# A change to a kernel

A Trainium2 kernel in raw Bass for eight cores. Each change is traced through the code before it is run; then its result is given, and at the end why.

## The inputs

From the reference program:

~~~python
kernel_name = 'mk_seq_preln_d1_jaxref_1024_80472a'
def setup_inputs(seed: int = 0):
    np.random.seed(seed)
    _w = jnp.asarray
    def _L0_attn_setup():
        import jax, jax.numpy as jnp
        import numpy as np
        B, S, D, H, DH, FF = (4, 4096, 1024, 16, 64, 4096)
        EPS = 1e-06
        def _layer_norm(x, g, b):
            m = jnp.mean(x, axis=-1, keepdims=True)
            v = jnp.mean(jnp.square(x - m), axis=-1, keepdims=True)
            return (x - m) * jax.lax.rsqrt(v + 1e-05) * g + b
        key = jax.random.key(seed)
        ks = jax.random.split(key, 8)
        s = 0.02
        return {'src': jax.random.normal(ks[0], (B, S, D), dtype=jnp.float32), 'Wq': jax.random.normal(ks[1], (D, H * DH), dtype=jnp.float32) * s, 'bq': jnp.zeros((H * DH,), jnp.float32), 'Wk': jax.random.normal(ks[2], (D, H * DH), dtype=jnp.float32) * s, 'bk': jnp.zeros((H * DH,), jnp.float32), 'Wv': jax.random.normal(ks[3], (D, H * DH), dtype=jnp.float32) * s, 'bv': jnp.zeros((H * DH,), jnp.float32), 'Wo': jax.random.normal(ks[4], (H * DH, D), dtype=jnp.float32) * s, 'bo': jnp.zeros((D,), jnp.float32), 'W1': jax.random.normal(ks[5], (D, FF), dtype=jnp.float32) * s, 'b1': jnp.zeros((FF,), jnp.float32), 'W2': jax.random.normal(ks[6], (FF, D), dtype=jnp.float32) * s, 'b2': jnp.zeros((D,), jnp.float32), 'g1': jnp.ones((D,), jnp.float32), 'be1': jnp.zeros((D,), jnp.float32), 'g2': jnp.ones((D,), jnp.float32), 'be2': jnp.zeros((D,), jnp.float32)}
    _L0_attn_in = _L0_attn_setup()
    def _L0_ffn_setup():
        import jax, jax.numpy as jnp
        import numpy as np
        R = 64
        key = jax.random.key(seed)
        k1, k2, k3 = jax.random.split(key, 3)
        B, S, D_IN, D_OUT = (8, 4096, 1024, 1024)
        x = jax.random.normal(k1, (B, S, D_IN), dtype=jnp.float32)
        weight = jax.random.normal(k2, (D_OUT, D_IN), dtype=jnp.float32) * (1.0 / np.sqrt(D_IN))
        disha = jax.random.normal(k3, (R, D_OUT), dtype=jnp.float32) * 0.01
        return {'x': x, 'weight': weight, 'disha': disha}
    _L0_ffn_in = _L0_ffn_setup()
    _d = {
        "L0_attn_src": _L0_attn_in["src"],
        "L0_attn_Wq": _L0_attn_in["Wq"],
        "L0_attn_bq": _L0_attn_in["bq"],
        "L0_attn_Wk": _L0_attn_in["Wk"],
        "L0_attn_bk": _L0_attn_in["bk"],
        "L0_attn_Wv": _L0_attn_in["Wv"],
        "L0_attn_bv": _L0_attn_in["bv"],
        "L0_attn_Wo": _L0_attn_in["Wo"],
        "L0_attn_bo": _L0_attn_in["bo"],
        "L0_attn_W1": _L0_attn_in["W1"],
        "L0_attn_b1": _L0_attn_in["b1"],
        "L0_attn_W2": _L0_attn_in["W2"],
        "L0_attn_b2": _L0_attn_in["b2"],
        "L0_attn_g1": _L0_attn_in["g1"],
        "L0_attn_be1": _L0_attn_in["be1"],
        "L0_attn_g2": _L0_attn_in["g2"],
        "L0_attn_be2": _L0_attn_in["be2"],
        "L0_ffn_weight": _L0_ffn_in["weight"],
        "L0_ffn_disha": _L0_ffn_in["disha"],
    }
    _x0 = _d["L0_attn_src"]
    _d["L0_attn_src"] = jax.random.normal(jax.random.fold_in(jax.random.key(seed), 1), (8, 4096, 1024), dtype=_x0.dtype)
    del _x0
    return _d
~~~

## The kernel

This version passes the check below. Parts that the changes do not touch are left out, as marked.

~~~python
import contextlib
import numpy as np
import ml_dtypes
import concourse.bass as bass
import concourse.mybir as mybir
from concourse.bass_utils import run_bass_kernel_spmd
F32 = mybir.dt.float32
BF16 = mybir.dt.bfloat16
U8 = mybir.dt.uint8
AF = mybir.ActivationFunctionType
ALU = mybir.AluOpType
S, D, P, T, H, DH, FF = 4096, 1024, 128, 32, 16, 64, 4096
NCH = D // P
NFCH = FF // P
NSUP = T // 2
NG = T // 4
HALF = 512
EPS_LN = 1e-5
EPS_Z = 1e-6
BF = np.dtype(ml_dtypes.bfloat16)
def build_nc():
    nc = bass.Bass("TRN2", target_bir_lowering=False, dynamic_dma_scratch_size=2048)
    x_d = nc.dram_tensor("x", [S, D], F32, kind="ExternalInput").ap()
    wq_d = nc.dram_tensor("Wq", [D, D], F32, kind="ExternalInput").ap()
    wk_d = nc.dram_tensor("Wk", [D, D], F32, kind="ExternalInput").ap()
    wv_d = nc.dram_tensor("Wv", [D, D], F32, kind="ExternalInput").ap()
    wo_d = nc.dram_tensor("Wo", [D, D], F32, kind="ExternalInput").ap()
    w1_d = nc.dram_tensor("W1", [D, FF], F32, kind="ExternalInput").ap()
    w2_d = nc.dram_tensor("W2", [FF, D], F32, kind="ExternalInput").ap()
    wf_d = nc.dram_tensor("WfT", [D, D], F32, kind="ExternalInput").ap()
    dsh_d = nc.dram_tensor("disha2", [P, D], F32, kind="ExternalInput").ap()
    bqc_d = nc.dram_tensor("bqc", [P, NCH], F32, kind="ExternalInput").ap()
    bvc_d = nc.dram_tensor("bvc", [P, NCH], F32, kind="ExternalInput").ap()
    b1_d = nc.dram_tensor("b1c", [P, NFCH], F32, kind="ExternalInput").ap()
    bkb_d = nc.dram_tensor("bkr", [P, D], F32, kind="ExternalInput").ap()
    bob_d = nc.dram_tensor("bor", [P, D], F32, kind="ExternalInput").ap()
    b2b_d = nc.dram_tensor("b2r", [P, D], F32, kind="ExternalInput").ap()
    g1_d = nc.dram_tensor("g1r", [P, D], F32, kind="ExternalInput").ap()
    be1_d = nc.dram_tensor("be1r", [P, D], F32, kind="ExternalInput").ap()
    g2_d = nc.dram_tensor("g2r", [P, D], F32, kind="ExternalInput").ap()
    be2_d = nc.dram_tensor("be2r", [P, D], F32, kind="ExternalInput").ap()
    idb_d = nc.dram_tensor("identb", [P, P], BF16, kind="ExternalInput").ap()
    one_d = nc.dram_tensor("onesb", [P, P], BF16, kind="ExternalInput").ap()
    out_d = nc.dram_tensor("out", [S, D], F32, kind="ExternalOutput").ap()
    qt_d = nc.dram_tensor("qt_s", [NSUP, P, 2, NCH, P], BF16, kind="Internal").ap()
    xb_d = nc.dram_tensor("xb_s", [T, P, D], F32, kind="Internal").ap()
    ARENA = 227072
    es = contextlib.ExitStack()
    with es:
        arena = es.enter_context(nc.sbuf_tensor("arena", [P, ARENA], U8))
        av = arena.ap()
        def VF(off, n):
            return av[:, off:off + 4 * n].bitcast(F32)
        def VB(off, n):
            return av[:, off:off + 2 * n].bitcast(BF16)
        def chunks(v):
            return v.rearrange("p (c s) -> p c s", c=NCH)
        w2_v = [VB(2048 * c, D) for c in range(NFCH)]
        REG = [65536 + 16384 * r for r in range(6)]
# ... lines 60 to 62 left out
        wk_v = chunks(VB(REG[1], NCH * D))
        wv_v = chunks(VB(REG[4], NCH * D))
        wq_v = chunks(VB(REG[5], NCH * D))
        wo_v = chunks(VB(REG[2], NCH * D))
        W = 163840
        srcT = [chunks(VB(REG[3], NCH * 512)), chunks(VB(REG[3] + 8192, NCH * 512)),
                chunks(VB(W + 53248, NCH * 512))]
        xbuf = [VF(W, D), VF(W + 4096, D)]
        zf = VF(W + 8192, D)
        kacc = VF(W + 12288, D)
        xbst = VF(W + 16384, D)
        be2b = VF(W + 20480, D)
        kbf = [VB(W + 24576, D), VB(W + 26624, D)]
        vbf = [VB(W + 28672, D), VB(W + 30720, D)]
        srcbf = [VB(W + 32768, D), VB(W + 34816, D)]
        kahi, kalo = srcbf
        qst = [VB(W + 36864 + 4096 * h, 2 * D).rearrange("p (u c s) -> p u c s", u=4, c=4)
               for h in range(2)]
        zq = [VB(2048 * 31, 512), VB(2048 * 31 + 1024, 512)]
        bk1b = VF(W + 45056, D)
        eq = [VB(W + 49152, 512), VB(W + 50176, 512)]
        ebf = VB(W + 51200, D)
        slot = [VF(W + 4096 * k, D) for k in range(6)]
        g1b, be1b = VF(W + 24576, D), VF(W + 28672, D)
        bob = VB(W + 57344, D)
        nb = VB(W + 34816, D)
        g2b = VF(W + 36864, D)
        dsh2 = g2b
        x1T = [chunks(VB(W + 45056, NCH * 256)), chunks(VB(W + 40960, NCH * 256))]
# ... lines 92 to 99 left out
        onesb = VB(o + 256, P)
        b1c = VF(o + 512, NFCH)
        mrc = VF(o + 640, 2 * T).rearrange("p (k t) -> p k t", k=2)
        m0c, r0c = VF(o + 640, T), VF(o + 768, T)
        nm0c = VF(o + 896, T)
        bqc, bq1c = VF(o + 1024, NCH), VF(o + 1056, NCH)
        bvc, kscol = VF(o + 1088, NCH), VF(o + 1120, NCH)
        bnst = [VF(o + 1152 + 48 * k, 12).rearrange("p (k n) -> p k n", k=2) for k in range(6)]
# ... lines 108 to 117 left out
        psY = es.enter_context(nc.psum_tensor("psY", [P, 2048], F32))
        psH = es.enter_context(nc.psum_tensor("psH", [P, 1024], F32))
        psS = es.enter_context(nc.psum_tensor("psS", [P, 1024], F32))
        psK, psV = psY[:, 0:1024], psY[:, 1024:2048]
# ... lines 122 to 124 left out
        sbf = [psS.ap().bitcast(BF16)[:, 1024 * k:1024 * (k + 1)] for k in range(2)]
        psT = sbf[1]
        ps_ks = sbank[1][:, 0:NCH]
        def sema(name):
            return es.enter_context(nc.semaphore(name))
        s_id, s_const, s_rows = sema("id_in"), sema("const_in"), sema("rows_in")
        s_wk, s_wv, s_wq, s_wo = sema("wk_in"), sema("wv_in"), sema("wq_in"), sema("wo_in")
        s_w2, s_w1 = sema("w2_in"), [sema("w1_in%d" % j) for j in range(4)]
        s_x = [sema("x_in0"), sema("x_in1")]
        s_xbst = sema("xb_out")
        s_qst, s_q = [sema("qt_out0"), sema("qt_out1")], sema("qt_in")
        s_q1, s_g1, s_g2, s_bo, s_b2 = (sema("qt1_in"), sema("g1_in"), sema("g2_in"),
                                        sema("bo_in"), sema("b2_in"))
        s_xs, s_xb = [sema("xs_in0"), sema("xs_in1")], sema("xb_in")
        s_wf, s_dsh = [sema("wf_in0"), sema("wf_in1")], sema("dsh_in")
        s_out = [sema("out0"), sema("out1")]
        a_mem, a_bn, a_var, a_ln, a_rstd = (sema("a_mem"), sema("a_bn"), sema("a_var"),
                                            sema("a_ln"), sema("a_rstd"))
        a_src, a_tr, a_ev, a_k, a_v, a_z = (sema("a_src"), sema("a_tr"), sema("a_ev"),
                                            sema("a_k"), sema("a_v"), sema("a_z"))
        a_ke, a_kb, a_vb, a_kv, a_ks, a_xb = (sema("a_ke"), sema("a_kb"), sema("a_vb"),
                                              sema("a_kv"), sema("a_ks"), sema("a_xb"))
# ... lines 147 to 166 left out
        def home(j, sub):
            return slot[2 * (j % 3) + sub]
        def side(j):
            return slot[2 * ((j + 2) % 3) + 1]
        def ring(j, k):
            return slot[2 * (j % 3) + 1][:, HALF * (k % 2):HALF * (k % 2 + 1)]
        def qbuf(j):
            return qs1 if j == 1 else qs
        q_last = [sbank[0], ybank[2], sbank[0], ybank[3]]
        def q_bank(n):
            return sbank[0] if n < NCH * (NG - 2) else q_last[n % 4]
        def sync_a(sy):
            sy.dma_start(identb[:, :], idb_d).then_inc(s_id, 16)
            for t in range(T):
                if t >= 2:
                    sy.wait_ge(a_xb, t - 1)
                    sy.dma_start(xb_d[t - 2], xbst[:, :]).then_inc(s_xbst, 16)
                    sy.wait_ge(a_src, t - 1)
                sy.dma_start(xbuf[t % 2][:, :], x_d[t * P:(t + 1) * P, :]).then_inc(s_x[t % 2], 16)
                if t == 1:
                    for dst, src in [(bqc, bqc_d), (bk1b, bkb_d)]:
                        sy.dma_start(dst[:, :], src).then_inc(s_const, 16)
                    for dst, src in [(be2b, be2_d), (onesb, one_d), (b1c, b1_d), (bvc, bvc_d)]:
                        sy.dma_start(dst[:, :], src).then_inc(s_rows, 16)
            for t in (T - 2, T - 1):
                sy.wait_ge(a_xb, t + 1)
                sy.dma_start(xb_d[t], xbst[:, :]).then_inc(s_xbst, 16)
        def pool_a(gp):
            def x_be2(t):
                gp.wait_ge(s_x[t % 2], 16 * (t // 2 + 1))
                if t >= 1:
                    gp.wait_ge(s_xbst, 16 * t)
                else:
                    gp.wait_ge(s_rows, 64)
                gp.tensor_tensor(xbst[:, :], xbuf[t % 2][:, :], be2b[:, :], ALU.add).then_inc(a_xb, 1)
            def k_sum(t):
                gp.wait_ge(a_kb, t + 1)
                if t == 0:
                    gp.tensor_copy(kacc[:, :], kbf[0][:, :]).then_inc(a_ks, 1)
                else:
                    gp.wait_ge(a_ks, t)
                    gp.tensor_tensor(kacc[:, :], kacc[:, :], kbf[t % 2][:, :],
                                     ALU.add).then_inc(a_ks, 1)
            for w in range(NCH):
                gp.dma_start(wk_v[:, w, :], wk_d[w * P:(w + 1) * P, :]).then_inc(s_wk, 16)
            for w in range(NCH):
                gp.dma_start(wv_v[:, w, :], wv_d[w * P:(w + 1) * P, :]).then_inc(s_wv, 16)
            for w in range(NCH):
                gp.dma_start(wq_v[:, w, :], wq_d[w * P:(w + 1) * P, :]).then_inc(s_wq, 16)
            x_be2(0)
            x_be2(1)
            for t in range(T):
                if t + 2 < T:
                    x_be2(t + 2)
                k_sum(t)
                if t < NFCH - 1:
                    gp.dma_start(w2_v[t][:, :], w2_d[t * P:(t + 1) * P, :]).then_inc(s_w2, 16)
                if t < NCH:
                    gp.dma_start(wo_v[:, t, :], wo_d[t * P:(t + 1) * P, :]).then_inc(s_wo, 16)
                elif t < 2 * NCH:
                    w = t - NCH
                    gp.dma_start(w1_v[0][:, w, :],
                                 w1_d[w * P:(w + 1) * P, 0:D]).then_inc(s_w1[0], 16)
        def q_exp(sc, n):
            c = n % NCH
            sc.wait_ge(a_q, n + 1)
            if n >= 2:
                sc.wait_ge(a_qt, n - 1)
            sc.activation(eq[n % 2][:, :], q_bank(n), AF.Exp, bias=bqc[:, c:c + 1])
            sc.activation(zq[n % 2][:, :], q_bank(n), AF.Identity,
                          bias=bq1c[:, c:c + 1]).then_inc(a_qe, 1)
        def q_store(eng, g, h):
            eng.wait_ge(a_qt, NCH * g + 4 * (h + 1))
            for u in range(2):
                eng.dma_start(qt_d[2 * g + u][:, :, 4 * h:4 * h + 4, :],
                              qst[h][:, 2 * u:2 * u + 2, :, :]).then_inc(s_qst[h], 16)
        def act_a(sc):
            def rstd(t):
                sc.wait_ge(a_var, t + 1)
                sc.activation(r0c[:, t:t + 1], r0c[:, t:t + 1], AF.Ln, bias=EPS_LN).then_inc(a_ln, 1)
                sc.wait_ge(a_ln, t + 1)
                sc.activation(r0c[:, t:t + 1], r0c[:, t:t + 1], AF.Exp,
                              scale=-0.5).then_inc(a_rstd, 1)
            def k_exp(t):
                sc.wait_ge(a_z, t + 1)
                if t >= 1:
                    sc.wait_ge(a_kb, t)
                sc.activation(ebf[:, :], zf[:, :], AF.Exp, bias=-1.0).then_inc(a_ke, 1)
            def v_out(t):
                sc.wait_ge(a_v, t + 1)
                if t >= 2:
                    sc.wait_ge(a_kv, t - 1)
                sc.activation(vbf[t % 2][:, :], psV, AF.Copy).then_inc(a_vb, 1)
            def evac(t):
                g, lo = t // 4, (t % 4) * P
                sc.wait_ge(a_tr, t + 1)
                if g >= 3:
                    sc.wait_ge(a_q, NCH * (g - 2))
                sc.activation(srcT[g % 3][:, :, lo:lo + P], chunks(psT), AF.Copy).then_inc(a_ev, 1)
            sc.wait_ge(a_mem, 3)
            rstd(0)
            rstd(1)
            evac(0)
            for t in range(T):
                if t + 1 < T:
                    evac(t + 1)
                if t + 2 < T:
                    rstd(t + 2)
                if 7 <= t < T - 4 and t % 4 == 3:
                    q_store(sc, t // 4 - 1, 0)
                if t >= 9 and t % 4 == 1:
                    q_store(sc, t // 4 - 2, 1)
                if t == 4:
                    sc.wait_ge(a_mem, 6)
                k_exp(t)
                if 4 <= t < T - 4:
                    q_exp(sc, 2 * (t - 4))
                v_out(t)
                if 4 <= t < T - 4:
                    q_exp(sc, 2 * (t - 4) + 1)
        def q_out(v, n):
            g, c = n // NCH, n % NCH
            v.wait_ge(a_qe, n + 1)
            if c % 4 == 0 and g >= 1:
                v.wait_ge(s_qst[c // 4], 32 * g)
            v.scalar_tensor_tensor(qst[c // 4][:, :, c % 4, :],
                                   eq[n % 2][:, :].rearrange("p (u s) -> p u s", u=4), 1.0,
                                   zq[n % 2][:, :].rearrange("p (u s) -> p u s", u=4),
                                   ALU.min, ALU.max).then_inc(a_qt, 1)
        def dve_a(v):
            def stats(t):
                p = t % 2
                v.wait_ge(s_x[p], 16 * (t // 2 + 1))
                if t >= 2:
                    v.wait_ge(a_var, t - 1)
                v.bn_stats(bnst[p][:, 0, :], xbuf[p][:, 0:512])
                v.bn_stats(bnst[p][:, 1, :], xbuf[p][:, 512:1024]).then_inc(a_bn, 1)
                v.wait_ge(a_bn, t + 1)
                v.bn_aggr(mrc[:, :, t], bnst[p][:, :, :]).then_inc(a_var, 1)
            def norm(t):
                if t >= 2:
                    v.wait_ge(a_tr, t - 1)
                v.wait_ge(a_rstd, t + 1)
                v.tensor_scalar(srcbf[t % 2][:, :], xbuf[t % 2][:, :], m0c[:, t:t + 1],
                                r0c[:, t:t + 1], ALU.subtract, ALU.mult).then_inc(a_src, 1)
            def k_in(t):
                v.wait_ge(a_k, t + 1)
                if t >= 1:
                    v.wait_ge(a_kb, t)
                else:
                    v.wait_ge(a_mem, 6)
                v.tensor_tensor(zf[:, :], psK, bk1b[:, :], ALU.add).then_inc(a_z, 1)
            def k_out(t):
                v.wait_ge(a_ke, t + 1)
                if t >= 2:
                    v.wait_ge(a_kv, t - 1)
                    v.wait_ge(a_ks, t - 1)
                v.scalar_tensor_tensor(kbf[t % 2][:, :], ebf[:, :], 1.0, zf[:, :], ALU.min,
                                       ALU.max).then_inc(a_kb, 1)
            v.memset(ec[:, 0:1], EPS_LN).then_inc(a_mem, 1)
            v.memset(km1[:, 0:1], -1.0).then_inc(a_mem, 1)
            v.memset(kez[:, 0:1], EPS_Z).then_inc(a_mem, 1)
            v.memset(mhc[:, 0:1], -0.5).then_inc(a_mem, 1)
            stats(0)
            stats(1)
            norm(0)
            norm(1)
            v.wait_ge(s_const, 32)
            v.tensor_scalar(bk1b[:, :], bk1b[:, :], 1.0, None, ALU.add).then_inc(a_mem, 1)
            v.tensor_scalar(bq1c[:, :], bqc[:, :], 1.0, None, ALU.add).then_inc(a_mem, 1)
            stats(2)
            for t in range(T):
                if t + 2 < T:
                    norm(t + 2)
                k_in(t)
                k_out(t)
                if 4 <= t < T - 4:
                    q_out(v, 2 * (t - 4))
                if t + 3 < T:
                    stats(t + 3)
                if 4 <= t < T - 4:
                    q_out(v, 2 * (t - 4) + 1)
        def q_proj(te, n):
            g, c = n // NCH, n % NCH
            if n < NCH * (NG - 2):
                if n >= 1:
                    te.wait_ge(a_qe, n)
            elif n % 2 == 0:
                te.wait_ge(a_qe, n - 1 if n > NCH * (NG - 2) else n)
            elif n < NCH * (NG - 2) + 4:
                te.wait_ge(a_vb, T)
            else:
                te.wait_ge(a_qe, n - 3)
            for w in range(NCH):
                ii = te.matmul(q_bank(n), wq_v[:, w, c * P:(c + 1) * P], srcT[g % 3][:, w, :],
                               start=(w == 0), stop=(w == NCH - 1))
            ii.then_inc(a_q, 1)
        def kv_sum(te, t):
            te.wait_ge(a_kb, t + 1)
            te.wait_ge(a_vb, t + 1)
            for c in range(NCH):
                ii = te.matmul(psH[:, c * P:(c + 1) * P], vbf[t % 2][:, c * P:(c + 1) * P],
                               kbf[t % 2][:, c * P:(c + 1) * P],
                               start=(t == 0 and c in (0, 4)), stop=(t == T - 1 and c in (3, 7)))
            ii.then_inc(a_kv, 1)
        def pe_a(te):
            def src_tr(t):
                te.wait_ge(a_src, t + 1)
                if t >= 1:
                    te.wait_ge(a_ev, t)
                else:
                    te.wait_ge(s_id, 16)
                for c in range(NCH):
                    ii = te.transpose(psT[:, c * P:(c + 1) * P],
                                      srcbf[t % 2][:, c * P:(c + 1) * P], identb[:, :])
                ii.then_inc(a_tr, 1)
            def proj(t, ps, wgt, done):
                lo = (t % 4) * P
                for w in range(NCH):
                    for nh in range(2):
                        ii = te.matmul(ps[:, nh * 512:(nh + 1) * 512],
                                       srcT[(t // 4) % 3][:, w, lo:lo + P],
                                       wgt[:, w, nh * 512:(nh + 1) * 512],
                                       start=(w == 0), stop=(w == NCH - 1))
                ii.then_inc(done, 1)
            src_tr(0)
            for t in range(T):
                if t + 1 < T:
                    src_tr(t + 1)
                te.wait_ge(a_ev, t + 1)
                if t == 0:
                    te.wait_ge(s_wk, 16 * NCH)
                else:
                    te.wait_ge(a_z, t)
                proj(t, psK, wk_v, a_k)
                if t == 4:
                    te.wait_ge(s_wq, 16 * NCH)
                if 4 <= t < T - 4:
                    q_proj(te, 2 * (t - 4))
                if t == 0:
                    te.wait_ge(s_wv, 16 * NCH)
                else:
                    te.wait_ge(a_vb, t)
                proj(t, psV, wv_v, a_v)
                if 4 <= t < T - 4:
                    q_proj(te, 2 * (t - 4) + 1)
                if t >= 1:
                    kv_sum(te, t - 1)
        def x_in(sy, j, sub):
            sy.dma_start(home(j, sub)[:, :], x_d[(2 * j + sub) * P:(2 * j + sub + 1) * P, :]
                         ).then_inc(s_xs[sub], 16)
        def src_norm(sc, j, sub):
            t = 2 * j + sub
            sc.wait_ge(s_xs[sub], 16 * (j + 1))
            sc.activation(home(j, sub)[:, :], home(j, sub)[:, :], AF.Identity,
                          bias=nm0c[:, t:t + 1], scale=r0c[:, t:t + 1]).then_inc(b_src, 1)
        def bo_add(gp, j, sub):
            gp.wait_ge(b_src, 2 * j + sub + 1)
            gp.tensor_tensor(home(j, sub)[:, :], home(j, sub)[:, :], bob[:, :],
                             ALU.add).then_inc(b_bo, 1)
        def attn(te, j, sub, nh, bank):
            for c in range(NCH):
                ii = te.matmul(bank, qbuf(j)[:, sub, c, :],
                               m_v[:, c, nh * HALF:(nh + 1) * HALF], start=(c == 0),
                               stop=(c == NCH - 1))
            ii.then_inc(b_at, 1)
        def t_add(v, j, sub, nh, bank):
            half = home(j, sub)[:, nh * HALF:(nh + 1) * HALF]
            v.wait_ge(b_at, 4 * j + 2 * sub + nh + 1)
            v.wait_ge(b_bo, 2 * j + sub + 1)
            v.tensor_tensor(half, bank, half, ALU.add).then_inc(b_t, 1)
        def t_stats(v, j, sub):
            n = 2 * j + sub + 1
            v.wait_ge(b_t, 2 * n)
            v.bn_stats(bnst[sub][:, 0, :], home(j, sub)[:, 0:512])
            v.bn_stats(bnst[sub][:, 1, :], home(j, sub)[:, 512:1024]).then_inc(b_bnt, 1)
            v.wait_ge(b_bnt, n)
            v.bn_aggr(mvt[sub][:, :], bnst[sub][:, :, :]).then_inc(b_mvt, 1)
        def t_rstd(gp, j, sub):
            gp.wait_ge(b_mvt, 2 * j + sub + 1)
            gp.tensor_scalar(rt[sub][:, :], mvt[sub][:, 1:2], EPS_LN, None,
                             ALU.add).then_inc(b_et, 1)
            gp.wait_ge(b_et, 2 * j + sub + 1)
            gp.tensor_tensor(rt[sub][:, :], rt[sub][:, :], mhc[:, :], ALU.pow).then_inc(b_rt, 1)
        def x1(v, j, sub):
# ... lines 452 to 457 left out
            v.scalar_tensor_tensor(hm[:, :], hm[:, :], rt[sub][:, 0:1], be1b[:, :], ALU.mult,
                                   ALU.add).then_inc(b_x1, 1)
        def x1_cast(sc, j, sub):
            sc.wait_ge(b_x1, 2 * j + sub + 1)
# ... lines 462 to 465 left out
            elif j == 1:
                sc.wait_ge(b_tx, 2)
            sc.activation(nb[:, :], home(j, sub)[:, :], AF.Copy).then_inc(b_x1b, 1)
        def b2_add(gp, j, sub):
            gp.wait_ge(b_x1b, 2 * j + sub + 1)
            gp.tensor_tensor(home(j, sub)[:, :], home(j, sub)[:, :], b2b[:, :],
                             ALU.add).then_inc(b_b2, 1)
        def x1_tr(te, j, sub, bank):
            te.wait_ge(b_x1b, 2 * j + sub + 1)
            for c in range(NCH):
                ii = te.transpose(bank[:, c * P:(c + 1) * P], nb[:, c * P:(c + 1) * P],
                                  identb[:, :])
            ii.then_inc(b_tx, 1)
        def x1_out(sc, j, sub, bank):
            sc.wait_ge(b_tx, 2 * j + sub + 1)
            if j >= 2:
# ... lines 482 to 485 left out
            sc.activation(x1T[j % 2][:, :, sub * P:(sub + 1) * P], chunks(bank),
                          AF.Copy).then_inc(b_xT, 1)
        def q_in(sy, j):
            sy.dma_start(qs[:, :, :, :], qt_d[j]).then_inc(s_q, 16)
        def den(te, j, k, bank, done):
            for c in (2 * k, 2 * k + 1):
                lo = 256 * (c % 2)
                ii = te.matmul(bank[:, lo:lo + 256].rearrange("p (u s) -> p u s", u=2),
                               ksb[:, c, :], qbuf(j)[:, :, c, :], start=(c % 2 == 0),
                               stop=(c % 2 == 1))
            ii.then_inc(done, 1)
        def den_out(sc, j, k, bank):
            sc.wait_ge(b_den, 4 * (j - 2) + k + 1)
            if k >= 2:
                sc.wait_ge(b_qh, 4 * (j - 2) + k - 1)
            elif j >= 3:
                sc.wait_ge(s_out[1], 16 * (j - 2))
            sc.activation(ring(j, k), bank, AF.Identity, bias=EPS_Z).then_inc(b_de, 1)
        def q_hat(v, j, k, z, done):
            pair = qbuf(j)[:, :, 2 * k:2 * k + 2, :].rearrange("p u c s -> p c u s")
            v.tensor_tensor(pair, pair, z.rearrange("p (c u s) -> p c u s", c=2, u=2),
                            ALU.mult).then_inc(done, 1)
        def q_scale(v, j, k):
            n = 4 * (j - 2) + k + 1
            v.wait_ge(b_de, n)
            v.reciprocal(ring(j, k), ring(j, k)).then_inc(b_rc, 1)
            v.wait_ge(b_rc, n)
            q_hat(v, j, k, ring(j, k), b_qh)
        def xb_in(sy, j, sub):
            sy.dma_start(side(j)[:, :], xb_d[2 * j + sub]).then_inc(s_xb, 16)
        def u_add(v, j, k):
            half = home(j, k // 2)[:, (k % 2) * HALF:(k % 2 + 1) * HALF]
            v.wait_ge(b_yd, 4 * j + k + 1)
            v.wait_ge(b_b2, 2 * j + k // 2 + 1)
            v.tensor_tensor(half, ybank[k], half, ALU.add).then_inc(b_u, 1)
        def u_stats(v, j, sub):
            n = 2 * j + sub + 1
            v.wait_ge(b_u, 2 * n)
            v.bn_stats(bnst[2 + sub][:, 0, :], home(j, sub)[:, 0:512])
            v.bn_stats(bnst[2 + sub][:, 1, :], home(j, sub)[:, 512:1024]).then_inc(b_bnu, 1)
            v.wait_ge(b_bnu, n)
            v.bn_aggr(mvu[sub][:, :], bnst[2 + sub][:, :, :]).then_inc(b_mvu, 1)
        def u_rstd(gp, j, sub):
            gp.wait_ge(b_mvu, 2 * j + sub + 1)
            gp.tensor_scalar(ru[sub][:, :], mvu[sub][:, 1:2], EPS_LN, None,
                             ALU.add).then_inc(b_eu, 1)
            gp.wait_ge(b_eu, 2 * j + sub + 1)
            gp.tensor_tensor(ru[sub][:, :], ru[sub][:, :], mhc[:, :], ALU.pow).then_inc(b_ru, 1)
# ... lines 534 to 540 left out
        def xa(v, j, sub):
# ... lines 542 to 545 left out
            v.scalar_tensor_tensor(hm[:, :], hm[:, :], ru[sub][:, 0:1], side(j)[:, :], ALU.mult,
                                   ALU.add).then_inc(b_xa, 1)
            v.wait_ge(b_xa, n)
            v.bn_stats(bnst[4 + sub][:, 0, :], hm[:, 0:512])
            v.bn_stats(bnst[4 + sub][:, 1, :], hm[:, 512:1024]).then_inc(b_bnx, 1)
            v.wait_ge(b_bnx, n)
            v.bn_aggr(mvx[sub][:, :], bnst[4 + sub][:, :, :]).then_inc(b_mvx, 1)
        def x_rstd(gp, j, sub):
            gp.wait_ge(b_mvx, 2 * j + sub + 1)
            gp.tensor_scalar(rx[sub][:, :], mvx[sub][:, 1:2], EPS_LN, None,
                             ALU.add).then_inc(b_ex, 1)
            gp.wait_ge(b_ex, 2 * j + sub + 1)
            gp.tensor_tensor(rx[sub][:, :], rx[sub][:, :], mhc[:, :], ALU.pow).then_inc(b_rx, 1)
        def n_norm(v, j, sub):
            n = 2 * j + sub + 1
            v.wait_ge(b_rx, n)
            if sub == 0:
                v.wait_ge(b_tx, min(2 * j + 4, 2 * NSUP))
            else:
                v.wait_ge(b_tn, 2 * j + 1)
            v.tensor_scalar(nb[:, :], home(j, sub)[:, :], mvx[sub][:, 0:1], rx[sub][:, 0:1],
                            ALU.subtract, ALU.mult).then_inc(b_n, 1)
        def n_tr(te, j, sub, bank):
            te.wait_ge(b_n, 2 * j + sub + 1)
            for c in range(NCH):
                ii = te.transpose(bank[:, c * P:(c + 1) * P], nb[:, c * P:(c + 1) * P],
                                  identb[:, :])
            ii.then_inc(b_tn, 1)
        def n_out(sc, j, sub, bank):
            n = 2 * j + sub + 1
            sc.wait_ge(b_tn, n)
            if n >= 2:
                sc.wait_ge(b_wf, 2 * (n - 1))
            sc.activation(nT[:, :, :], chunks(bank), AF.Copy).then_inc(b_nT, 1)
        def final(te, j, sub, nh, bank):
            te.wait_ge(b_nT, 2 * j + sub + 1)
            for c in range(NCH):
                ii = te.matmul(bank, nT[:, c, :], wf_v[:, c, nh * HALF:(nh + 1) * HALF],
                               start=(c == 0), stop=(c == NCH - 1))
            ii.then_inc(b_wf, 1)
        def o_add(v, j, sub, nh, bank):
            half = home(j, sub)[:, nh * HALF:(nh + 1) * HALF]
            v.wait_ge(b_wf, 4 * j + 2 * sub + nh + 1)
            v.tensor_tensor(half, bank, half, ALU.add).then_inc(b_o, 1)
        def o_store(sy, j, sub):
            t = 2 * j + sub
            sy.wait_ge(b_o, 2 * t + 2)
            sy.dma_start(out_d[t * P:(t + 1) * P, :], home(j, sub)[:, :]).then_inc(s_out[sub], 16)
# ... lines 594 to 597 left out
        def sync_f(sy):
            sy.wait_ge(a_src, T)
            sy.wait_ge(a_xb, T)
            x_in(sy, 0, 0)
            x_in(sy, 0, 1)
            sy.wait_ge(a_kb, T)
            sy.wait_ge(a_q, Q0)
            q_in(sy, 0)
            sy.dma_start(qs1[:, :, :, :], qt_d[1]).then_inc(s_q1, 16)
            sy.wait_ge(a_kv, T)
            sy.wait_ge(a_ks, T)
            sy.dma_start(g1b[:, :], g1_d).then_inc(s_g1, 16)
            sy.dma_start(be1b[:, :], be1_d).then_inc(s_g1, 16)
# ... lines 611 to 613 left out
            sy.wait_ge(b_src, 2)
            x_in(sy, 1, 0)
            x_in(sy, 1, 1)
            q_store(sy, NG - 2, 1)
            q_store(sy, NG - 1, 0)
            q_store(sy, NG - 1, 1)
            sy.wait_ge(s_xbst, 16 * T)
        def pool_f(gp):
            gp.wait_ge(a_mem, 6)
            gp.wait_ge(a_q, Q0)
            gp.dma_start(bob[:, :], bob_d).then_inc(s_bo, 16)
            gp.wait_ge(a_k, T)
            for w in range(NCH):
                gp.dma_start(w1_v[1][:, w, :],
                             w1_d[w * P:(w + 1) * P, D:2 * D]).then_inc(s_w1[1], 16)
            gp.wait_ge(f_ks, 1)
            gp.dma_start(b2b[:, :], b2b_d).then_inc(s_b2, 16)
            gp.wait_ge(s_bo, 16)
            bo_add(gp, 0, 0)
            bo_add(gp, 0, 1)
            gp.wait_ge(f_m, 16)
            for w in range(NCH):
                gp.dma_start(w1_v[2][:, w, :],
                             w1_d[w * P:(w + 1) * P, 2 * D:3 * D]).then_inc(s_w1[2], 16)
            t_rstd(gp, 0, 0)
            bo_add(gp, 1, 0)
            t_rstd(gp, 0, 1)
            bo_add(gp, 1, 1)
            gp.wait_ge(s_b2, 16)
            b2_add(gp, 0, 0)
            b2_add(gp, 0, 1)
            gp.wait_ge(a_q, NCH * NG)
            gp.wait_ge(a_qt, NCH * NG)
            gp.dma_start(w2_v[NFCH - 1][:, :],
                         w2_d[(NFCH - 1) * P:NFCH * P, :]).then_inc(s_w2, 16)
            for w in range(NCH):
                gp.dma_start(w1_v[3][:, w, :],
                             w1_d[w * P:(w + 1) * P, 3 * D:4 * D]).then_inc(s_w1[3], 16)
        def act_f(sc):
            def m_out(j):
                c, nh = j // 2, j % 2
                sc.wait_ge(f_m, j + 1)
                sc.activation(m_v[:, c, nh * HALF:(nh + 1) * HALF], mbank[j % 4],
                              AF.Copy).then_inc(f_me, 1)
            def z_inv(j, k, bank):
                n = 4 * j + k + 1
                sc.wait_ge(f_den, n)
                if n >= 3:
                    sc.wait_ge(f_q, n - 2)
                sc.activation(zring[k % 2], bank, AF.Ln, bias=EPS_Z).then_inc(f_ln, 1)
                sc.wait_ge(f_ln, n)
                sc.activation(zring[k % 2], zring[k % 2], AF.Exp, scale=-1.0).then_inc(f_z, 1)
            q_exp(sc, Q0)
            q_exp(sc, Q0 + 1)
# ... lines 668 to 691 left out
        def dve_f(v):
            def m_out(j):
                c, nh = j // 2, j % 2
                v.wait_ge(f_m, j + 1)
                v.tensor_copy(m_v[:, c, nh * HALF:(nh + 1) * HALF], mbank[j % 4]).then_inc(f_md, 1)
            def z_mul(j, k):
                v.wait_ge(f_z, 4 * j + k + 1)
                q_hat(v, j, k, zring[k % 2], f_q)
# ... lines 700 to 877 left out
        def y_done(n):
            return n + 1 - (n + 1) // NFCH
# ... lines 880 to 1048 left out
        LAST = NSUP - 1
        def sync_e(sy):
            sy.wait_ge(b_xa, 2 * LAST + 1)
            xb_in(sy, LAST, 1)
            o_store(sy, LAST, 0)
            o_store(sy, LAST, 1)
            sy.wait_ge(s_out[0], 16 * NSUP)
            sy.wait_ge(s_out[1], 16 * NSUP)
        def pool_e(gp):
            u_rstd(gp, LAST, 0)
            u_rstd(gp, LAST, 1)
            x_rstd(gp, LAST, 0)
            x_rstd(gp, LAST, 1)
        def act_e(sc):
            n_out(sc, LAST, 0, sbf[0])
            n_out(sc, LAST, 1, sbf[1])
# ... lines 1065 to 1093 left out
            def _(sy):
                sync_a(sy)
                sync_f(sy)
                for i in range(NSUP):
                    sync_b(sy, i)
                sync_e(sy)
            @blk.gpsimd
            def _(gp):
                pool_a(gp)
                pool_f(gp)
                for i in range(NSUP):
                    pool_b(gp, i)
                pool_e(gp)
            @blk.scalar
            def _(sc):
                act_a(sc)
                act_f(sc)
                for i in range(NSUP):
                    act_b(sc, i)
                act_e(sc)
            @blk.vector
            def _(v):
                dve_a(v)
                dve_f(v)
                for i in range(NSUP):
                    dve_b(v, i)
                dve_e(v)
            @blk.tensor
            def _(te):
                pe_a(te)
                pe_f(te)
                for i in range(NSUP):
                    pe_b(te, i)
                pe_e(te)
    return nc
def kernel(**inputs):
    x = np.asarray(inputs["L0_attn_src"], dtype=np.float32)
    B = x.shape[0]
    w = {k: np.asarray(v, dtype=np.float32) for k, v in inputs.items()}
    def rows(name):
        return np.ascontiguousarray(np.broadcast_to(w[name], (P, D)))
    def cols(name, n):
        return np.ascontiguousarray(w[name].reshape(n, P).T)
# ... lines 1137 to 1159 left out
~~~

## The check

Each version is built for the chip and then run in the instruction-level simulator with its race detector on. The run must end, and the outputs must be finite and agree with the reference within bounds. A version can fail by a data race, a semaphore race, a deadlock, NaN or inf, wrong values, a read of memory that it has not written, or a refusal by the build. The simulator fills memory that was never written with NaN and refuses most reads of bytes that still belong to an earlier tile.

## Change 1, to the kernel above

~~~diff
--- before.py
+++ after.py
@@ -82,6 +82,9 @@
         bk1b = VF(W + 45056, D)
         eq = [VB(W + 49152, 512), VB(W + 50176, 512)]
         ebf = VB(W + 51200, D)
+        xe = [VF(2048 * (16 + 2 * k), D) for k in range(6)]
+        kx = [VB(2048 * 28, D), VB(2048 * 29, D)]
+        zf1, ebf1 = VF(2048 * 14, D), VB(2048 * 30, D)
         slot = [VF(W + 4096 * k, D) for k in range(6)]
         g1b, be1b = VF(W + 24576, D), VF(W + 28672, D)
         bob = VB(W + 57344, D)
@@ -128,9 +131,13 @@
         def sema(name):
             return es.enter_context(nc.semaphore(name))
         s_id, s_const, s_rows = sema("id_in"), sema("const_in"), sema("rows_in")
-        s_wk, s_wv, s_wq, s_wo = sema("wk_in"), sema("wv_in"), sema("wq_in"), sema("wo_in")
+        s_wk = [sema("wk_in%d" % w) for w in range(NCH)]
+        s_wv = [sema("wv_in%d" % w) for w in range(NCH)]
+        s_wq, s_wo = sema("wq_in"), sema("wo_in")
         s_w2, s_w1 = sema("w2_in"), [sema("w1_in%d" % j) for j in range(4)]
         s_x = [sema("x_in0"), sema("x_in1")]
+        s_xe = [sema("xe_in%d" % k) for k in range(6)]
+        s_x01, s_xeo = [sema("x0_out"), sema("x1_out")], sema("xe_out")
         s_xbst = sema("xb_out")
         s_qst, s_q = [sema("qt_out0"), sema("qt_out1")], sema("qt_in")
         s_q1, s_g1, s_g2, s_bo, s_b2 = (sema("qt1_in"), sema("g1_in"), sema("g2_in"),
@@ -172,53 +179,103 @@
             return slot[2 * (j % 3) + 1][:, HALF * (k % 2):HALF * (k % 2 + 1)]
         def qbuf(j):
             return qs1 if j == 1 else qs
+        def k_bank(t):
+            return [psK, psV, psH.ap(), psK][t] if t < 4 else psK
+        def v_bank(t):
+            return [psV, psH.ap(), psK, psV][t] if t < 4 else psV
         q_last = [sbank[0], ybank[2], sbank[0], ybank[3]]
         def q_bank(n):
             return sbank[0] if n < NCH * (NG - 2) else q_last[n % 4]
+        def x_buf(t):
+            return xe[t - 2] if 2 <= t < 8 else xbuf[t % 2]
+        def k_buf(t):
+            return kx[t - 2] if t in (2, 3) else kbf[t % 2]
+        def z_buf(t):
+            return zf1 if t in (1, 3) else zf
+        def e_buf(t):
+            return ebf1 if t in (1, 3) else ebf
+        def x_done(eng, t):
+            if 2 <= t < 8:
+                eng.wait_ge(s_xe[t - 2], 16)
+            else:
+                eng.wait_ge(s_x[t % 2], 16 if t < 2 else 16 * (t // 2 - 2))
+        def k_free(eng, t, done):
+            if t >= 6:
+                eng.wait_ge(done, t - 1)
+            elif t >= 4:
+                eng.wait_ge(done, t - 3)
         def sync_a(sy):
+            def x_load(t):
+                sy.dma_start(x_buf(t)[:, :], x_d[t * P:(t + 1) * P, :]
+                             ).then_inc(s_xe[t - 2] if 2 <= t < 8 else s_x[t % 2], 16)
+            def x_keep(t):
+                sy.wait_ge(a_xb, t + 1)
+                if t >= 8:
+                    sy.dma_start(xb_d[t], xbst[:, :]).then_inc(s_xbst, 16)
+                else:
+                    sy.dma_start(xb_d[t], x_buf(t)[:, :]
+                                 ).then_inc(s_x01[t] if t < 2 else s_xeo, 16)
+            x_load(0)
             sy.dma_start(identb[:, :], idb_d).then_inc(s_id, 16)
-            for t in range(T):
-                if t >= 2:
-                    sy.wait_ge(a_xb, t - 1)
-                    sy.dma_start(xb_d[t - 2], xbst[:, :]).then_inc(s_xbst, 16)
-                    sy.wait_ge(a_src, t - 1)
-                sy.dma_start(xbuf[t % 2][:, :], x_d[t * P:(t + 1) * P, :]).then_inc(s_x[t % 2], 16)
+            for t in range(1, 4):
+                x_load(t)
+            for dst, src in [(bqc, bqc_d), (bk1b, bkb_d)]:
+                sy.dma_start(dst[:, :], src).then_inc(s_const, 16)
+            sy.wait_ge(s_wk[NCH - 1], 16)
+            x_load(4)
+            x_load(5)
+            sy.wait_ge(s_wv[NCH - 1], 16)
+            for dst, src in [(be2b, be2_d), (onesb, one_d), (b1c, b1_d), (bvc, bvc_d)]:
+                sy.dma_start(dst[:, :], src).then_inc(s_rows, 16)
+            x_load(6)
+            x_load(7)
+            for t in range(8):
+                x_keep(t)
                 if t == 1:
-                    for dst, src in [(bqc, bqc_d), (bk1b, bkb_d)]:
-                        sy.dma_start(dst[:, :], src).then_inc(s_const, 16)
-                    for dst, src in [(be2b, be2_d), (onesb, one_d), (b1c, b1_d), (bvc, bvc_d)]:
-                        sy.dma_start(dst[:, :], src).then_inc(s_rows, 16)
+                    for u in range(2):
+                        sy.wait_ge(s_x01[u], 16)
+                        sy.wait_ge(a_src, u + 1)
+                        x_load(8 + u)
+            for t in range(10, T):
+                x_keep(t - 2)
+                sy.wait_ge(a_src, t - 1)
+                x_load(t)
             for t in (T - 2, T - 1):
-                sy.wait_ge(a_xb, t + 1)
-                sy.dma_start(xb_d[t], xbst[:, :]).then_inc(s_xbst, 16)
+                x_keep(t)
         def pool_a(gp):
             def x_be2(t):
-                gp.wait_ge(s_x[t % 2], 16 * (t // 2 + 1))
-                if t >= 1:
-                    gp.wait_ge(s_xbst, 16 * t)
-                else:
+                x_done(gp, t)
+                if t == 0:
                     gp.wait_ge(s_rows, 64)
-                gp.tensor_tensor(xbst[:, :], xbuf[t % 2][:, :], be2b[:, :], ALU.add).then_inc(a_xb, 1)
+                if t >= 9:
+                    gp.wait_ge(s_xbst, 16 * (t - 8))
+                if t < 8:
+                    gp.wait_ge(a_src, t + 1)
+                gp.tensor_tensor(xbst[:, :] if t >= 8 else x_buf(t)[:, :], x_buf(t)[:, :],
+                                 be2b[:, :], ALU.add).then_inc(a_xb, 1)
             def k_sum(t):
                 gp.wait_ge(a_kb, t + 1)
                 if t == 0:
                     gp.tensor_copy(kacc[:, :], kbf[0][:, :]).then_inc(a_ks, 1)
                 else:
                     gp.wait_ge(a_ks, t)
-                    gp.tensor_tensor(kacc[:, :], kacc[:, :], kbf[t % 2][:, :],
+                    gp.tensor_tensor(kacc[:, :], kacc[:, :], k_buf(t)[:, :],
                                      ALU.add).then_inc(a_ks, 1)
             for w in range(NCH):
-                gp.dma_start(wk_v[:, w, :], wk_d[w * P:(w + 1) * P, :]).then_inc(s_wk, 16)
+                gp.dma_start(wk_v[:, w, :], wk_d[w * P:(w + 1) * P, :]).then_inc(s_wk[w], 16)
             for w in range(NCH):
-                gp.dma_start(wv_v[:, w, :], wv_d[w * P:(w + 1) * P, :]).then_inc(s_wv, 16)
+                gp.dma_start(wv_v[:, w, :], wv_d[w * P:(w + 1) * P, :]).then_inc(s_wv[w], 16)
             for w in range(NCH):
                 gp.dma_start(wq_v[:, w, :], wq_d[w * P:(w + 1) * P, :]).then_inc(s_wq, 16)
+            for t in range(4):
+                k_sum(t)
             x_be2(0)
             x_be2(1)
             for t in range(T):
                 if t + 2 < T:
                     x_be2(t + 2)
-                k_sum(t)
+                if t >= 4:
+                    k_sum(t)
                 if t < NFCH - 1:
                     gp.dma_start(w2_v[t][:, :], w2_d[t * P:(t + 1) * P, :]).then_inc(s_w2, 16)
                 if t < NCH:
@@ -249,14 +306,16 @@
                               scale=-0.5).then_inc(a_rstd, 1)
             def k_exp(t):
                 sc.wait_ge(a_z, t + 1)
-                if t >= 1:
+                if t >= 4:
                     sc.wait_ge(a_kb, t)
-                sc.activation(ebf[:, :], zf[:, :], AF.Exp, bias=-1.0).then_inc(a_ke, 1)
+                elif t >= 2:
+                    sc.wait_ge(a_kb, t - 1)
+                sc.activation(e_buf(t)[:, :], z_buf(t)[:, :], AF.Exp, bias=-1.0).then_inc(a_ke, 1)
             def v_out(t):
                 sc.wait_ge(a_v, t + 1)
                 if t >= 2:
                     sc.wait_ge(a_kv, t - 1)
-                sc.activation(vbf[t % 2][:, :], psV, AF.Copy).then_inc(a_vb, 1)
+                sc.activation(vbf[t % 2][:, :], v_bank(t), AF.Copy).then_inc(a_vb, 1)
             def evac(t):
                 g, lo = t // 4, (t % 4) * P
                 sc.wait_ge(a_tr, t + 1)
@@ -267,22 +326,40 @@
             rstd(0)
             rstd(1)
             evac(0)
-            for t in range(T):
-                if t + 1 < T:
+            evac(1)
+            rstd(2)
+            rstd(3)
+            evac(2)
+            evac(3)
+            for t in range(4):
+                k_exp(t)
+            rstd(4)
+            rstd(5)
+            v_out(0)
+            v_out(1)
+            evac(4)
+            v_out(2)
+            v_out(3)
+            evac(5)
+            sc.wait_ge(a_mem, 6)
+            for t in range(4, T):
+                if 5 <= t < T - 1:
                     evac(t + 1)
-                if t + 2 < T:
+                if 5 <= t < T - 2:
                     rstd(t + 2)
                 if 7 <= t < T - 4 and t % 4 == 3:
                     q_store(sc, t // 4 - 1, 0)
                 if t >= 9 and t % 4 == 1:
                     q_store(sc, t // 4 - 2, 1)
+                k_exp(t)
+                if 5 <= t < T - 4:
+                    q_exp(sc, 2 * (t - 4))
                 if t == 4:
-                    sc.wait_ge(a_mem, 6)
-                k_exp(t)
-                if 4 <= t < T - 4:
-                    q_exp(sc, 2 * (t - 4))
+                    rstd(6)
                 v_out(t)
-                if 4 <= t < T - 4:
+                if t == 4:
+                    q_exp(sc, 0)
+                if t < T - 4:
                     q_exp(sc, 2 * (t - 4) + 1)
         def q_out(v, n):
             g, c = n // NCH, n % NCH
@@ -296,32 +373,33 @@
         def dve_a(v):
             def stats(t):
                 p = t % 2
-                v.wait_ge(s_x[p], 16 * (t // 2 + 1))
+                x_done(v, t)
                 if t >= 2:
                     v.wait_ge(a_var, t - 1)
-                v.bn_stats(bnst[p][:, 0, :], xbuf[p][:, 0:512])
-                v.bn_stats(bnst[p][:, 1, :], xbuf[p][:, 512:1024]).then_inc(a_bn, 1)
+                v.bn_stats(bnst[p][:, 0, :], x_buf(t)[:, 0:512])
+                v.bn_stats(bnst[p][:, 1, :], x_buf(t)[:, 512:1024]).then_inc(a_bn, 1)
                 v.wait_ge(a_bn, t + 1)
                 v.bn_aggr(mrc[:, :, t], bnst[p][:, :, :]).then_inc(a_var, 1)
             def norm(t):
                 if t >= 2:
                     v.wait_ge(a_tr, t - 1)
                 v.wait_ge(a_rstd, t + 1)
-                v.tensor_scalar(srcbf[t % 2][:, :], xbuf[t % 2][:, :], m0c[:, t:t + 1],
+                v.tensor_scalar(srcbf[t % 2][:, :], x_buf(t)[:, :], m0c[:, t:t + 1],
                                 r0c[:, t:t + 1], ALU.subtract, ALU.mult).then_inc(a_src, 1)
             def k_in(t):
                 v.wait_ge(a_k, t + 1)
-                if t >= 1:
+                if t >= 4:
                     v.wait_ge(a_kb, t)
-                else:
+                elif t >= 2:
+                    v.wait_ge(a_kb, t - 1)
+                elif t == 0:
                     v.wait_ge(a_mem, 6)
-                v.tensor_tensor(zf[:, :], psK, bk1b[:, :], ALU.add).then_inc(a_z, 1)
+                v.tensor_tensor(z_buf(t)[:, :], k_bank(t), bk1b[:, :], ALU.add).then_inc(a_z, 1)
             def k_out(t):
                 v.wait_ge(a_ke, t + 1)
-                if t >= 2:
-                    v.wait_ge(a_kv, t - 1)
-                    v.wait_ge(a_ks, t - 1)
-                v.scalar_tensor_tensor(kbf[t % 2][:, :], ebf[:, :], 1.0, zf[:, :], ALU.min,
+                k_free(v, t, a_kv)
+                k_free(v, t, a_ks)
+                v.scalar_tensor_tensor(k_buf(t)[:, :], e_buf(t)[:, :], 1.0, z_buf(t)[:, :], ALU.min,
                                        ALU.max).then_inc(a_kb, 1)
             v.memset(ec[:, 0:1], EPS_LN).then_inc(a_mem, 1)
             v.memset(km1[:, 0:1], -1.0).then_inc(a_mem, 1)
@@ -331,20 +409,38 @@
             stats(1)
             norm(0)
             norm(1)
+            stats(2)
+            stats(3)
+            norm(2)
             v.wait_ge(s_const, 32)
             v.tensor_scalar(bk1b[:, :], bk1b[:, :], 1.0, None, ALU.add).then_inc(a_mem, 1)
             v.tensor_scalar(bq1c[:, :], bqc[:, :], 1.0, None, ALU.add).then_inc(a_mem, 1)
-            stats(2)
-            for t in range(T):
-                if t + 2 < T:
+            norm(3)
+            k_in(0)
+            k_in(1)
+            k_out(0)
+            k_in(2)
+            k_out(1)
+            k_in(3)
+            k_out(2)
+            k_out(3)
+            stats(4)
+            stats(5)
+            norm(4)
+            norm(5)
+            for t in range(4, T):
+                if 5 <= t < T - 2:
                     norm(t + 2)
                 k_in(t)
                 k_out(t)
-                if 4 <= t < T - 4:
+                if t == 4:
+                    stats(6)
+                    norm(6)
+                if t < T - 4:
                     q_out(v, 2 * (t - 4))
                 if t + 3 < T:
                     stats(t + 3)
-                if 4 <= t < T - 4:
+                if t < T - 4:
                     q_out(v, 2 * (t - 4) + 1)
         def q_proj(te, n):
             g, c = n // NCH, n % NCH
@@ -366,7 +462,7 @@
             te.wait_ge(a_vb, t + 1)
             for c in range(NCH):
                 ii = te.matmul(psH[:, c * P:(c + 1) * P], vbf[t % 2][:, c * P:(c + 1) * P],
-                               kbf[t % 2][:, c * P:(c + 1) * P],
+                               k_buf(t)[:, c * P:(c + 1) * P],
                                start=(t == 0 and c in (0, 4)), stop=(t == T - 1 and c in (3, 7)))
             ii.then_inc(a_kv, 1)
         def pe_a(te):
@@ -389,29 +485,70 @@
                                        wgt[:, w, nh * 512:(nh + 1) * 512],
                                        start=(w == 0), stop=(w == NCH - 1))
                 ii.then_inc(done, 1)
+            def part(t, w, ps, wgt, done):
+                for nh in range(2):
+                    ii = te.matmul(ps[:, nh * 512:(nh + 1) * 512],
+                                   srcT[0][:, w, t * P:(t + 1) * P],
+                                   wgt[:, w, nh * 512:(nh + 1) * 512],
+                                   start=(w == 0), stop=(w == NCH - 1))
+                if w == NCH - 1:
+                    ii.then_inc(done, 1)
             src_tr(0)
-            for t in range(T):
+            src_tr(1)
+            for w in range(NCH):
+                if w == 0:
+                    te.wait_ge(a_ev, 2)
+                te.wait_ge(s_wk[w], 16)
+                part(0, w, k_bank(0), wk_v, a_k)
+                part(1, w, k_bank(1), wk_v, a_k)
+                if w == 4:
+                    src_tr(2)
+                if w == 5:
+                    te.wait_ge(a_ev, 3)
+                    for u in range(6):
+                        part(2, u, k_bank(2), wk_v, a_k)
+                if w >= 6:
+                    part(2, w, k_bank(2), wk_v, a_k)
+            src_tr(3)
+            te.wait_ge(a_ev, 4)
+            te.wait_ge(a_z, 1)
+            proj(3, k_bank(3), wk_v, a_k)
+            te.wait_ge(a_z, 3)
+            for w in range(NCH):
+                te.wait_ge(s_wv[w], 16)
+                part(0, w, v_bank(0), wv_v, a_v)
+                part(1, w, v_bank(1), wv_v, a_v)
+            src_tr(4)
+            te.wait_ge(a_z, 4)
+            proj(2, v_bank(2), wv_v, a_v)
+            te.wait_ge(a_vb, 2)
+            kv_sum(te, 0)
+            proj(3, v_bank(3), wv_v, a_v)
+            kv_sum(te, 1)
+            src_tr(5)
+            te.wait_ge(a_ev, 5)
+            te.wait_ge(a_vb, 3)
+            proj(4, psK, wk_v, a_k)
+            kv_sum(te, 2)
+            te.wait_ge(a_vb, 4)
+            proj(4, psV, wv_v, a_v)
+            kv_sum(te, 3)
+            te.wait_ge(s_wq, 16 * NCH)
+            q_proj(te, 0)
+            q_proj(te, 1)
+            for t in range(5, T):
                 if t + 1 < T:
                     src_tr(t + 1)
                 te.wait_ge(a_ev, t + 1)
-                if t == 0:
-                    te.wait_ge(s_wk, 16 * NCH)
-                else:
-                    te.wait_ge(a_z, t)
+                te.wait_ge(a_z, t)
                 proj(t, psK, wk_v, a_k)
-                if t == 4:
-                    te.wait_ge(s_wq, 16 * NCH)
-                if 4 <= t < T - 4:
+                if t < T - 4:
                     q_proj(te, 2 * (t - 4))
-                if t == 0:
-                    te.wait_ge(s_wv, 16 * NCH)
-                else:
-                    te.wait_ge(a_vb, t)
+                te.wait_ge(a_vb, t)
                 proj(t, psV, wv_v, a_v)
-                if 4 <= t < T - 4:
+                if t < T - 4:
                     q_proj(te, 2 * (t - 4) + 1)
-                if t >= 1:
-                    kv_sum(te, t - 1)
+                kv_sum(te, t - 1)
         def x_in(sy, j, sub):
             sy.dma_start(home(j, sub)[:, :], x_d[(2 * j + sub) * P:(2 * j + sub + 1) * P, :]
                          ).then_inc(s_xs[sub], 16)
@@ -617,7 +754,8 @@
             q_store(sy, NG - 2, 1)
             q_store(sy, NG - 1, 0)
             q_store(sy, NG - 1, 1)
-            sy.wait_ge(s_xbst, 16 * T)
+            sy.wait_ge(s_xbst, 16 * (T - 8))
+            sy.wait_ge(s_xeo, 16 * 6)
         def pool_f(gp):
             gp.wait_ge(a_mem, 6)
             gp.wait_ge(a_q, Q0)
~~~

### Trace

1. Hunks in order.
- Views: `xe[k]` at bytes 2048*(16+2k), `kx` at 2048*28 and 2048*29, `zf1` at 2048*14, `ebf1` at 2048*30. All lie inside `w2_v`.
- Semaphores: `s_wk` and `s_wv` become eight each; `s_xe[6]`, `s_x01[2]` and `s_xeo` are new.
- Helpers choose K/V banks among psK, psV and psH, and x/k/z/e buffers by t.
- `sync_a`: new load order; tiles 0..7 are stored from their x buffer.
- `pool_a`: in-place `x_be2` for t < 8, four `k_sum` calls first.
- `act_a`, `dve_a`, `pe_a`: tiles 0..3 and part of 4 unrolled; `part` interleaves K tiles by weight chunk.
- `sync_f`: waits for `s_xbst` 16*24 and `s_xeo` 96.

2. Byte map. `xe[0]` is 32768..36863, which is w2_v[16] and [17]; `xe[5]` is 53248..57343, w2_v[26] and [27]. `kx` is w2_v[28] and [29], `ebf1` w2_v[30], `zf1` w2_v[14] and [15]. `zq` keeps slot 31. The new views are disjoint and within 65536, so no space is added. Whether the left-out view lines alias them is not printed.

3. x counts. x0 gives `s_x[0]` 16; x8 gives 32, and `x_done` asks 16*(4-2) = 32. x10 asks 48, x31 asks 16*13 = 208 after x1, x9, ..., x31 (13 loads). Load 10 follows `x_keep(8)` (a_xb 9) and `a_src` 9, so x8's readers are finished. The load of x8 over x0 follows `sy.wait_ge(s_x01[u], 16)` and `a_src`. These counts agree.

4. Does in-place `x_be2` destroy x before norm reads it? `if t < 8: gp.wait_ge(a_src, t + 1)` closes it; stats precedes norm through `a_var` and `a_rstd`. For t = 9, `s_xbst` 16 is store 8; at t = 31 the wait is 368, stores 8..30. Each xbst store is finished before the next overwrite.

5. K banks. Tiles 0, 1, 2 use psK, psV, psH. `part(0,7)`, `part(1,7)`, `part(2,7)` raise `a_k` to 1, 2, 3 in PE order. Tile 2 at w = 5 runs u = 0..5, whose chunks have all been waited for, then w = 6 and 7. Its start flag is at u = 0 in psH, where no other group is open. Tile 3 into psK follows `a_z` 1, the read by `k_in(0)`. No overwrite comes early.

6. V banks. V0 in psV needs K1 read (a_z 2), and V1 in psH needs K2 read (a_z 3); `te.wait_ge(a_z, 3)` covers both. V2 in psK follows `a_z` 4. `kv_sum(0)` starts psH after `a_vb` 2, so V1 has been read; V3 in psV follows that wait too. proj(4) into psK waits `a_vb` 3, and into psV `a_vb` 4. Could PE write a bank while ACT or DVE reads it? These waits exclude it.

7. z, e and k buffers. `k_in(2)` reuses zf after a_kb 1, `k_in(3)` zf1 after a_kb 2, and `k_in(4)` waits 4. `k_exp(2)` and `k_exp(3)` wait a_kb 1 and 2. kbf[0] goes from tile 0 to tile 4: `k_free` asks 1 of both counts. kbf[1] at t = 5 asks 2; t = 6 asks 5, covering tile 4. vbf keeps a_kv t-1. Every reuse names the right last user.

8. Deadlock in the start? ACT order is rstd 0, 1, evac 0, 1, rstd 2, 3, evac 2, 3, k_exp 0..3. norm(2) needs a_tr 1 and a_rstd 3; src_tr(2) needs a_src 3 and a_ev 2. norm(3) needs a_tr 2, a_rstd 4 and the constants, which sync issues with no dependence. DVE k_in/k_out order agrees with ACT. stats(4) needs x4, issued after `s_wk[7]`. evac(4) follows v_out(1); PE issues src_tr(4) after V0 and V1. evac(5) follows v_out(3), and PE needs a_ev 5 for tile 4, not 6. The chain advances.

9. Tiles 4 and 5. ACT runs k_exp(4), rstd(6), v_out(4), q_exp(0), q_exp(1); DVE runs k_out(4), stats(6), norm(6), q_out(0), stats(7), q_out(1). PE issues q_proj(0) after V4, and q_proj(1) waits a_qe 1 from q_exp(0). At t = 5 norm(7), rstd(7) and evac(6) follow. Pool t = 5 needs a_src 8 for `x_be2(7)`, which norm(7) gives before k_out(6) asks a_ks 5. Stats, norms and evacs each cover 0..31 once. No cycle appears.

10. Who still reads the borrowed w2 slots when w2 arrives? For w2_v[14], pool has passed a_kb 15, so zf1 is dead. For w2_v[28], a_kb 29 implies `k_out(28)` passed a_kv 27, so kx is dead. ebf1 is dead at t = 30.

11. xe has one more reader: `sy.dma_start(xb_d[t], x_buf(t)[:, :])` with `s_xeo`. At pool t = 16, `gp.dma_start(w2_v[t][:, :], ...)` writes the first half of xe[0]. Pool has passed a_kb 17, a_src, a_xb in its own order and s_xbst up to 16*10 through `x_be2(18)`. None of these is `s_xeo`. Its only wait is `sy.wait_ge(s_xeo, 16 * 6)` in `sync_f`, after `a_src` T, far later. So by a direct wait no semaphore carries the completion of store 2 to the w2 write; likewise for xe[1]..xe[5] at t = 18..27.

12. Is there an indirect order? Store 2 is issued before store 8 on the SP queue, and pool waits for store 8. The Trainium skill's DMA page says completion is not FIFO per issuing engine. It also says that within one queue of one SDMA engine a later completion guarantees that an earlier descriptor has finished reading. Both stores have 128 partitions, so on silicon the source read of store 2 is very likely over before store 8 posts its full 16. The same page says placing both on one queue is not a substitute for a wait on the first DMA's semaphore. A detector that follows completion semaphores finds the read of xe[0] and the w2_v[16] write unordered; one that models ring-ordered reads accepts them.

13. `xb_d` readback follows the s_x01 waits, s_xbst 384 and s_xeo 96, so that side closes. Split s_wk and s_wv make each partial wait exact. pool_b and sync_b are left out and not needed here.

14. Ranking: the bank rotation, counts and start order hold. The one gap is the xb stores from xe against the w2 loads, certain in the wait structure though harmless in likely timing. The forecast is a data race on xe[0] and w2_v[16], with real doubt because same-queue reads may be credited as ordered.

Verdict before the run: it fails with a data race (chance of passing: 42 in 100).

### Result

The version passed the check. It also gave the right result on a Trainium2 chip.

## Why change 1 passed

A near version deadlocked:

~~~text
DeadlockException: Deadlock detected!
simulate(): machine quiescent with 5 timeline(s) still parked — deadlock:
  Core 0: ACT waits for DVE, DVE waits for ACT.
  Core 0: ACT is stuck at I-1361 (EventSemaphore, just before kernel.py:303): a_var (Sem156) is 6 and must be >= 7. DVE I-4190 (BNStatsAggregate, kernel.py:380) would add 1, but comes 9 instructions after I-4181, where DVE is stuck; 25 more instructions would add to it.
  Core 0: DVE is stuck at I-4181 (EventSemaphore, just before kernel.py:400): a_ke (Sem165) is 4 and must be >= 5. ACT I-1367 (Activation, kernel.py:313) would add 1, but comes 6 instructions after I-1361, where ACT is stuck; 27 more instructions would add to it.
[cut]
~~~

From that version to this one:

~~~diff
--- before.py
+++ after.py
@@ -346,5 +346,5 @@
                 if 5 <= t < T - 1:
                     evac(t + 1)
-                if t + 2 < T:
+                if 5 <= t < T - 2:
                     rstd(t + 2)
                 if 7 <= t < T - 4 and t % 4 == 3:
@@ -355,4 +355,6 @@
                 if 5 <= t < T - 4:
                     q_exp(sc, 2 * (t - 4))
+                if t == 4:
+                    rstd(6)
                 v_out(t)
                 if t == 4:
~~~

The start-up order is the easiest thing to break. For tile 6, DVE runs `k_out(4)` before `stats(6)`, and `k_out(4)` waits for `a_ke` 5, which only `k_exp(4)` on ACT raises. ACT must therefore issue `k_exp(4)` before it waits for `a_var` 7 in `rstd(6)`. Two lines arrange that: `if 5 <= t < T - 2:` keeps the loop's `rstd(t + 2)` out of trip 4, and `if t == 4: rstd(6)` comes after `k_exp(t)`. The near version had `if t + 2 < T:`, so ACT stopped with `a_var` at 6 while DVE stopped with `a_ke` at 4, exactly as the message says.

The other tight place is the store from `xe[0]` against the load into `w2_v[16]`. Store 2 is issued on SP before stores 8 to 17, and `x_be2(18)` on Pool waits for `s_xbst` 160 before that load. All these stores have 128 rows on both sides, so by the Trainium skill's DMA page each uses 16 engines, and a later completion on the same queue of an engine means that earlier descriptors have finished reading. Only a source read needs protection here. That the detector credits this rule is likely; its output does not say so.

The trace in hindsight. Steps 12 and 14 went wrong. Step 11 says that "no semaphore carries the completion of store 2 to the w2 write"; true only of a direct wait on `s_xeo`, and completion is not needed, since the load overwrites only the store's source. Step 12 quoted the rule that settles this, a later completion on the same queue implying finished earlier reads, then set it aside for "not a substitute". That warning concerns a DMA which reads what an earlier one wrote. How the detector treats ordered reads was assumed. Step 14 then called the gap "certain in the wait structure" and forecast a data race on `xe[0]` and `w2_v[16]`; the waits do order the read of store 2 before that load, and the run reported no race. The printed shapes `xb_d[t]` and `x_buf(t)`, the single SP issue order and `gp.wait_ge(s_xbst, 16 * (t - 8))` show the order.

Step 9 names the wrong link: `a_ks` 5 comes from `k_sum(4)` in Pool trip 4, behind `x_be2(6)` and `norm(6)`, not from trip 5 and `x_be2(7)`. Its conclusion stands. It also placed `rstd(6)` after `k_exp(4)` without noting that this order alone prevents a cycle.

To carry over. When a buffer is only the source of a store, check whether a later, awaited DMA on the same queue and the same engines proves that the read is over. When a pipeline start is unrolled by hand, check for each wait that its producer does not stand behind an instruction which the waiting engine issues later.
